# A change to a kernel

A Trainium2 kernel in raw Bass. Each change is traced through the code before it is run; then its result is given, and at the end why.

## The inputs

From the reference program:

~~~python
kernel_name = 'mk_gnn_ffn_d4_gnn_r8_c44b4f'
~~~

The reference program's inputs, by name, type and shape:

~~~text
x: float32 [1250, 512]
src: int32 [40000]
dst: int32 [40000]
edge_weight: float32 [40000]
L0_gnn_Wl0: float32 [512, 512]
L0_gnn_bl0: float32 [512]
L0_gnn_Wr0: float32 [512, 512]
L0_gnn_Wl1: float32 [512, 512]
L0_gnn_bl1: float32 [512]
L0_gnn_Wr1: float32 [512, 512]
L0_ffn_ln1_g: float32 [512]
L0_ffn_ln1_b: float32 [512]
L0_ffn_wq: float32 [512, 512]
L0_ffn_wk: float32 [512, 512]
L0_ffn_wv: float32 [512, 512]
L0_ffn_wo: float32 [512, 512]
L0_ffn_ln2_g: float32 [512]
L0_ffn_ln2_b: float32 [512]
L0_ffn_wr: float32 [512, 64]
L0_ffn_w1: float32 [64, 512, 256]
L0_ffn_b1: float32 [64, 256]
L0_ffn_w2: float32 [64, 256, 512]
L0_ffn_b2: float32 [64, 512]
L1_gnn_weight: float32 [512, 512]
L1_gnn_bias: float32 [512]
L1_ffn_gfc1_w: float32 [512, 512]
L1_ffn_gfc1_b: float32 [512]
L1_ffn_gfc2_w: float32 [8, 512]
L1_ffn_gfc2_b: float32 [8]
L1_ffn_W1: float32 [256, 512]
L1_ffn_b1: float32 [256]
L1_ffn_W2: float32 [512, 256]
L1_ffn_b2: float32 [512]
L1_ffn_ln_g: float32 [512]
L1_ffn_ln_b: float32 [512]
L1_ffn_tv_W1: float32 [8, 256, 512]
L1_ffn_tv_b1: float32 [8, 256]
L1_ffn_tv_W2: float32 [8, 512, 256]
L1_ffn_tv_b2: float32 [8, 512]
L1_ffn_tv_ln_g: float32 [8, 512]
L1_ffn_tv_ln_b: float32 [8, 512]
L2_gnn_W: float32 [3, 512, 512]
L2_gnn_b: float32 [3, 512]
L2_gnn_gamma: float32 [3, 512]
L2_gnn_beta: float32 [3, 512]
L2_ffn_Wr: float32 [512, 8]
L2_ffn_br: float32 [8]
L2_ffn_W1: float32 [8, 512, 512]
L2_ffn_b1: float32 [8, 512]
L2_ffn_W2: float32 [8, 512, 512]
L2_ffn_b2: float32 [8, 512]
L3_gnn_W: float32 [512, 512]
L3_gnn_b: float32 [512]
L3_ffn_ln1_g: float32 [512]
L3_ffn_ln1_b: float32 [512]
L3_ffn_ln2_g: float32 [512]
L3_ffn_ln2_b: float32 [512]
L3_ffn_wq: float32 [512, 512]
L3_ffn_bq: float32 [512]
L3_ffn_wk: float32 [512, 512]
L3_ffn_bk: float32 [512]
L3_ffn_wv: float32 [512, 512]
L3_ffn_bv: float32 [512]
L3_ffn_wo: float32 [512, 512]
L3_ffn_bo: float32 [512]
L3_ffn_router_w: float32 [512, 8]
L3_ffn_router_b: float32 [8]
L3_ffn_w1: float32 [8, 512, 256]
L3_ffn_b1: float32 [8, 256]
L3_ffn_w2: float32 [8, 256, 512]
L3_ffn_b2: float32 [8, 512]
~~~

## The kernel

This version passes the check below. Parts that the changes do not touch are left out, as marked.

~~~python
import concourse.bass as bass
from concourse import mybir
from contextlib import ExitStack, contextmanager
import numpy as np
N = 1250
D = 512
E = 40000
P = 125
T = N // P
C = D // 128
ET = E // P
RUN = 4
# ... lines 13 to 26 left out
class Steps:
    def __init__(self, eng, sem, base=0):
        self.eng, self.sem, self.base, self.n = eng, sem, base, 0
# ... lines 30 to 35 left out
def build_graph(nc, k, CT, WT, src_pt, dst_pt, w_pt, dst_rows, scr_minmax, scr_tab, beside):
    SLOTS = 8
    with ExitStack() as ctx:
        def sb(name, shape, dt=fp32):
            return ctx.enter_context(nc.sbuf_tensor(name, shape, dt))
        def sem(name):
            return ctx.enter_context(k.semaphore(nc, name))
# ... lines 43 to 66 left out
        with nc.Block() as block:
# ... lines 68 to 95 left out
            def _(v):
# ... lines 97 to 144 left out
                v.tensor_scalar(tl[:, 6:7], tf[:, 1:2], float(RUN), 1.0, ALU.mult, ALU.add).then_inc(lens_ready, 1)
# ... lines 146 to 166 left out
        with nc.Block() as block:
# ... lines 168 to 171 left out
            def _(v):
                def onehots(tile, nth, base):
# ... lines 174 to 178 left out
                    v.scalar_tensor_tensor(
# ... lines 180 to 183 left out
                        ALU.is_equal, ALU.mult).then_inc(onehots_ready, 1)
# ... lines 185 to 193 left out
            def _(pe):
                pe.sem_inc(onehots_used, SLOTS)
# ... lines 196 to 227 left out
            def _(act):
                act.sem_inc(window_staged, 2)
                act.sem_inc(parts_out, 4)
# ... lines 231 to 250 left out
class Kit:
    def __init__(self):
        self.names = 0
        self.used_semaphores = []
        self.lasting = None
    def name(self, base):
        self.names += 1
        return f"{base}_{self.names}"
    def gpsimd_dma_semaphore(self, nc, name):
        return self.lasting.enter_context(nc.semaphore(self.name(name)))
    @contextmanager
    def semaphore(self, nc, name):
        with nc.semaphore(name) as s:
            yield s
        self.used_semaphores.append(s)
    def clear_semaphores(self, nc):
        todo, self.used_semaphores = self.used_semaphores, []
        with nc.Block() as block:
            @block.gpsimd
# ... lines 270 to 285 stand in the diff
        def sem(name):
            return ctx.enter_context(k.semaphore(nc, k.name(name)))
        st = k.stats
        mv = sb("mean_var", [P, T, 2])
        sd = sb("std", [P, T])
        rs = sb("rstd", [P, T])
        stats, var_ready, std_ready, inv_ready = sem("stats"), sem("var_ready"), sem("std_ready"), sem("inv_ready")
# ... lines 293 to 299 stand in the diff
                    for i in range(T):
                        v.bn_stats(st[:, i, :], x[:, i, :]).then_inc(stats, 1)
                    v.wait_ge(stats, T)
                for i in range(T):
                    v.bn_aggr(mv[:, i, :], st[:, i, :]).then_inc(stats, 1)
                v.wait_ge(stats, T if have_stats else 2 * T)
                v.tensor_scalar(sd[:, :], mv[:, :, 1], eps, None, ALU.add).then_inc(var_ready, 1)
                v.wait_ge(std_ready, 1)
                v.reciprocal(rs[:, :], sd[:, :]).then_inc(inv_ready, 1)
                v.wait_ge(inv_ready, 1)
                for i in range(T):
                    v.tensor_scalar(xn[:, i, :], x[:, i, :], mv[:, i, 0:1], rs[:, i:i + 1], ALU.subtract, ALU.mult)\
                        .then_inc(rows_ready, 1)
            @block.scalar
            def _(act):
                act.wait_ge(var_ready, 1)
                act.activation(sd[:, :], sd[:, :], ACT.Sqrt).then_inc(std_ready, 1)
                if xT is not None:
                    copy_transposed(act, k, xT, transposed, copied, affine)
            if xT is not None:
                @block.tensor
                def _(pe):
                    transpose_rows(pe, k, xn, transposed, copied, rows_ready)
def transpose_rows(pe, k, xn, transposed, copied, rows_ready=None):
    g = 0
    for c0, cn in CH:
# ... lines 326 to 335 left out
def copy_transposed(act, k, xT, transposed, copied, affine=None):
    g = 0
    for c0, cn in CH:
        for c in range(C):
            act.wait_ge(transposed, g + 1)
            if affine is None:
                act.activation(xT[:, c, c0:c0 + cn], k.ps[:, g % 8, 0:cn], ACT.Copy).then_inc(copied, 1)
            else:
                act.activation(xT[:, c, c0:c0 + cn], k.ps[:, g % 8, 0:cn], ACT.Identity,
                               bias=affine[1][:, c:c + 1], scale=affine[0][:, c:c + 1]).then_inc(copied, 1)
            g += 1
def transpose_only(nc, k, xn, xT, beside=()):
    with k.semaphore(nc, k.name("loaded")) as loaded, k.semaphore(nc, k.name("transposed")) as transposed, \
            k.semaphore(nc, k.name("copied")) as copied:
# ... lines 350 to 357 left out
def load(nc, k, pairs):
    with k.semaphore(nc, k.name("loaded")) as loaded:
        with nc.Block() as block:
            @block.sync
            def _(sp):
                for dst, src in pairs:
                    sp.dma_start(dst, src).then_inc(loaded, 16)
                sp.wait_ge(loaded, 16 * len(pairs))
def stats_behind(v, k, x, i, done):
    if i:
        v.wait_ge(done, i)
        v.bn_stats(k.stats[:, i - 1, :], x[:, i - 1, :])
def rows_product(nc, k, terms, bias, finish, stats_of=None, biased=None):
    (engine, take), = finish.items()
    with k.semaphore(nc, k.name("summed")) as summed, k.semaphore(nc, k.name("taken")) as taken, \
            k.semaphore(nc, k.name("bias_added")) as bias_added:
        with nc.Block() as block:
# ... lines 375 to 383 left out
            def takes(eng):
                for i in range(T):
                    eng.wait_ge(summed, i + 1)
                    psum = k.ps[0:P, i % 8, :]
                    if bias is not None:
                        eng.tensor_tensor(biased[:, i % 2, :], psum, bias[:, :], ALU.add).then_inc(bias_added, 1)
# ... lines 390 to 400 left out
def columns_product(nc, k, terms, mchunks, take, reuse=None, beside=(), vector=None):
    with k.semaphore(nc, k.name("summed")) as summed, k.semaphore(nc, k.name("taken")) as taken, \
            k.semaphore(nc, k.name("loaded")) as loaded:
# ... lines 404 to 437 left out
def split(nc, k, pairs):
    with k.semaphore(nc, k.name("hi")) as hi_done:
# ... lines 440 to 456 left out
    S = T * D // N
    return view[:, :, :].rearrange("p t d -> p (t d)")[:, 0:S * N].rearrange("p (s n) -> p s n", s=S)
def linear_split(nc, k, lhsT, w, bias, y, matrix=None, beside=()):
    with ExitStack() as ctx:
        def sem(name):
            return ctx.enter_context(k.semaphore(nc, k.name(name)))
        summed, y_hi, taken, loaded = sem("summed"), sem("y_hi"), sem("taken"), sem("loaded")
# ... lines 464 to 470 left out
        with nc.Block() as block:
            @block.sync
            def _(sp):
# ... lines 474 to 480 left out
                for dst, src in beside:
                    sp.dma_start(dst, src).then_inc(loaded, 16)
                if beside:
                    sp.wait_ge(loaded, 16 * len(beside))
# ... lines 485 to 494 left out
            def _(act):
                for i in range(T):
# ... lines 497 to 499 left out
                    act.wait_ge(summed if bias is None else bias_added, i + 1)
                    act.activation(y[0][:, i, :], full(i), ACT.Copy).then_inc(y_hi, 1)
            @block.vector
            def _(v):
                for i in range(T):
# ... lines 505 to 508 left out
                    if bias is not None:
                        v.wait_ge(summed, i + 1)
                        v.tensor_tensor(full(i), k.ps[0:P, i % 8, :], bias[0][:, :], ALU.add).then_inc(bias_added, 1)
# ... lines 512 to 514 left out
def values(nc, k, x1, wraw, braw, V):
    with ExitStack() as ctx:
        def sb(name, shape, dt=fp32):
            return ctx.enter_context(nc.sbuf_tensor(k.name(name), shape, dt))
        wp = sb("wv_hi", [128, C, D], f32r), sb("wv_lo", [128, C, D], f32r)
        terms, parts = three_terms(x1, wp, C), [(wraw, *wp)]
# ... lines 521 to 525 left out
        split(nc, k, parts)
        if braw is not None:
            with nc.Block() as block:
                @block.vector
# ... lines 530 to 538 stand in the diff
            return ctx.enter_context(nc.sbuf_tensor(k.name(name), shape, dt))
        def sem(name):
            return ctx.enter_context(k.semaphore(nc, k.name(name)))
        def pair(name, shape):
            return sb(name + "_hi", shape, f32r), sb(name + "_lo", shape, f32r)
        wraw = room(128, (C, 128))
        wph, wpl = pair("w", [128, C, 128])
        bias = b_qk is not None
        bcol = sb("b_cols", [128, 2])
        LOADS = 32 if bias else 16
        Q1, Q2 = sb("Q_hi_twice", [128, 2, N], f32r), sb("Q_lo_max", [DH + 1, 2, N], f32r)
        K1, K2 = sb("K_hi_lo", [128, 2, N], f32r), sb("K_hi_one", [DH + 1, 2, N], f32r)
        VH, VL = pair("V", [P, T, 128])
        PT = spare(P, (2, N))
# ... lines 553 to 565 stand in the diff
        ROW = (SQ, SQ + 1, ST + 2)
        def three(pe, out, l, r, start, stop):
            pe.matmul(out, l[0], r[0], start=start, stop=False)
            pe.matmul(out, l[0], r[1], start=False, stop=False)
            return pe.matmul(out, l[1], r[0], start=False, stop=stop)
        def schedule(eng, tiles, between):
            first, second = range(HALF), range(HALF, T)
            tiles(0, 0, first, True, True)
            with eng.Fori(0, H // 2 - 1) as i:
                for j in range(2):
                    tiles(i * 2 + j, j, second, True, True)
                    between(i * 2 + j, j, bass.ds(i, 1), True, True)
                    tiles(i * 2 + (j + 1), 1 - j, first, True, True)
            tiles(H - 2, 0, second, True, False)
            between(H - 2, 0, slice(H // 2 - 1, H // 2), True, False)
            tiles(H - 1, 1, first, False, False)
            tiles(H - 1, 1, second, False, False)
            between(H - 1, 1, slice(H // 2 - 1, H // 2), False, False)
        with nc.Block() as block:
            @block.sync
            def _(sp):
                def load_weights(h, wait):
                    sp.wait_ge(w_split, wait)
                    sp.dma_start(wraw[:, :, :], w_qk[bass.ds(h, 1)].rearrange("o p c n -> p (o c) n"))\
# ... lines 590 to 598 stand in the diff
                pe.sem_inc(lo_done, 2)
                pe.wait_ge(ones_set, 5)
                def project(h, between=lambda: None, row=None):
                    pe.wait_ge(w_split, h + 2)
                    for n, (c0, cn) in enumerate(CH):
                        if row is not None and ST + n == ROW[2]:
                            pe.wait_ge(row_hi, row)
                        o = ps[:, ST + n, 0:cn]
                        for c in range(C):
                            mm = three(pe, o, (wph[:, c, :], wpl[:, c, :]), [x[:, c, c0:c0 + cn] for x in x1],
# ... lines 609 to 634 left out
                def rest_times_v(h, t):
                    pe.wait_ge(p_lo, h * T + (t + 3))
# ... lines 637 to 648 left out
                def tiles(h, j, those, has_next, has_second):
                    for t in those:
                        for n in range(3):
                            if t == 0:
                                ready = h * 9 + (12 + 3 * n) if has_next else H * 9
                                pe.wait_ge(qk_hi, ready)
                                pe.wait_ge(qk_lo, ready)
                                pe.wait_ge(row_hi, h * 3 + (n + 1))
                            score_t(h, j, t, n)
                            if has_next and n < 2:
                                score(h + 1, 1 - j, 3 * t + n)
                        if t == 1:
                            pe.wait_ge(ctx_out, h * 3 + 1)
                            pe.wait_ge(v_in, h * 2 + 2)
                        for n in range(3):
                            if t:
                                times_v(h, t - 1, n)
                            if has_next and n == 0:
                                score(h + 1, 1 - j, 3 * t + 2)
                        if t >= 2:
                            rest_times_v(h, t - 2)
                def between(h, j, chunk, has_next, has_second):
                    for n in range(3):
                        times_v(h, T - 1, n)
                    rest_times_v(h, T - 2)
                    if has_next:
                        pe.wait_ge(p_out, h * 30 + 30)
                        minus_max(h + 1)
                    rest_times_v(h, T - 1)
                    if has_second:
                        project(h + 2, row=h * 3 + 6)
# ... lines 680 to 693 left out
            def _(act):
                act.sem_inc(ctx_out, 1)
# ... lines 696 to 704 left out
                def take_projections(h, j):
                    bq, bk = bcol[0:DH, j:j + 1], bcol[DH:128, j:j + 1]
                    for n, (c0, cn) in enumerate(CH):
                        act.wait_ge(proj_done, h * 3 + (n + 1))
                        rounded(Q1[0:DH, j, c0:c0 + cn], ps[0:DH, ST + n, 0:cn], bq).then_inc(qk_hi, 1)
                        rounded(K1[0:DH, j, c0:c0 + cn], ps[DH:128, ST + n, 0:cn], bk).then_inc(qk_hi, 1)
                        rounded(K2[0:DH, j, c0:c0 + cn], ps[DH:128, ST + n, 0:cn], bk).then_inc(qk_hi, 1)
                def take_row(h, j):
                    for n, (c0, cn) in enumerate(CH):
                        act.wait_ge(row_done, h * 3 + (n + 1))
                        m = cn // P
                        act.activation(Q2[DH:DH + 1, j, c0:c0 + cn].rearrange("p (m q) -> p m q", m=m),
                                       ps[0:1, ROW[n], 0:m * (P + 1)].rearrange("p (m q) -> p m q", m=m)[:, :, 0:P],
                                       ACT.Copy).then_inc(row_hi, 1)
                def tiles(h, j, those, has_next, has_second):
                    for t in those:
                        act.wait_ge(pv_done, h * T + (max(t - 1, 0) + 1))
                        act.wait_ge(p_lo, h * T + (t + 1))
                        for n, (c0, cn) in enumerate(CH):
                            act.wait_ge(st_done, h * 30 + (3 * t + n + 1))
                            act.activation(PH[:, t % 2, c0:c0 + cn], ps[0:P, ST + n, 0:cn], ACT.Exp,
                                           scale=SCALE).then_inc(p_hi, 1)
                            act.activation(PT[:, t % 2, c0:c0 + cn], ps[0:P, ST + n, 0:cn], ACT.Exp,
                                           scale=SCALE).then_inc(p_out, 1)
# ... lines 729 to 735 stand in the diff
                    if has_next:
# ... lines 737 to 742 stand in the diff
                take_row(0, 0)
                schedule(act, tiles, between)
# ... lines 745 to 762 stand in the diff
                v.memset(VL[:, :, DH:128].bitcast(fp32), 0.0).then_inc(ones_set, 1)
                v.tensor_copy(eye[:, :], k.ident[0:P, 0:P + 1]).then_inc(ones_set, 1)
                def rest(out, psum, hi, b):
                    if bias:
                        return v.scalar_tensor_tensor(out, psum, b, hi, ALU.add, ALU.subtract)
                    return v.tensor_tensor(out, psum, hi, ALU.subtract)
                def take_projections(h, j):
                    bq, bk = bcol[0:DH, j:j + 1], bcol[DH:128, j:j + 1]
                    for n, (c0, cn) in enumerate(CH):
                        v.wait_ge(qk_hi, h * 9 + (3 * n + 3))
                        rest(K1[DH:128, j, c0:c0 + cn], ps[DH:128, ST + n, 0:cn],
                             K1[0:DH, j, c0:c0 + cn].bitcast(fp32), bk).then_inc(qk_lo, 1)
                        rest(Q2[0:DH, j, c0:c0 + cn], ps[0:DH, ST + n, 0:cn],
                             Q1[0:DH, j, c0:c0 + cn].bitcast(fp32), bq).then_inc(qk_lo, 1)
# ... lines 777 to 779 left out
                        else:
                            v.tensor_copy(Q1[DH:128, j, c0:c0 + cn], ps[0:DH, ST + n, 0:cn]).then_inc(qk_lo, 1)
# ... lines 782 to 785 left out
                def take_v(h):
                    v.tensor_copy(VH[:, :, 0:DH], Vall[:, :, bass.ds(h * DH, DH)]).then_inc(v_in, 1)
                    v.wait_ge(v_in, h * 2 + 1)
                    v.tensor_tensor(VL[:, :, 0:DH], Vall[:, :, bass.ds(h * DH, DH)], VH[:, :, 0:DH].bitcast(fp32),
# ... lines 790 to 795 left out
                            .then_inc(s_out, 1)
                def negate(h):
                    v.wait_ge(s_out, h * 30 + 30)
# ... lines 799 to 819 stand in the diff
                    if has_next:
                        negate(h + 1)
                        v.wait_ge(lo_done, h * T + (T + 2))
# ... lines 823 to 829 stand in the diff
                split_lo(1)
                for t in range(T):
                    maxima(0, t)
# ... lines 833 to 840 stand in the diff
            return ctx.enter_context(nc.sbuf_tensor(k.name(name), shape, dt))
        def sem(name):
            return ctx.enter_context(k.semaphore(nc, k.name(name)))
# ... lines 844 to 857 left out
        spare = sb("spare", [P, 2, T])
# ... lines 859 to 1032 left out
def experts(nc, k, r, rows_in, E_, F, R, tiles, func, w1, b1, w2, affine, buf, ybuf, dynamic, room=None, residual=None):
    FC = F // 128
    EPG = 2 if tiles == 1 else 1
    RING = 4
    ROUNDS = E_ // (RING * EPG)
    with ExitStack() as ctx:
        def sb(name, shape, dt=fp32):
            return ctx.enter_context(nc.sbuf_tensor(k.name(name), shape, dt))
        def sem(name):
            return ctx.enter_context(k.semaphore(nc, k.name(name)))
# ... lines 1043 to 1053 left out
        stored = [k.gpsimd_dma_semaphore(nc, "stored") for _ in range(2)]
# ... lines 1055 to 1069 left out
        def run(eng, body, after=None):
# ... lines 1071 to 1075 left out
        def run_ahead(eng, ahead, body, after=None):
# ... lines 1077 to 1100 left out
        with nc.Block() as block:
# ... lines 1102 to 1110 left out
            def _(pool):
# ... lines 1112 to 1117 left out
                def store(i, u, g):
                    for s in range(2):
                        pool.wait_ge(y_out[s], u + 2)
                        pool.dma_start(ybuf[rows_of(u, s), :], yb[:, s, :]).then_inc(stored[s], 16)
                    for s in range(2):
                        pool.wait_ge(stored[s], u * 16 + 16)
                        pool.sem_inc(yb_free[s], 1)
                run(pool, store)
            @block.tensor
            def _(pe):
                for g in range(RING):
                    pe.sem_inc(w_used[g], 1)
                for s in range(2):
                    pe.sem_inc(turned[s], 1)
                    pe.sem_inc(xT_out[s], 1)
# ... lines 1133 to 1162 left out
            def _(act):
# ... lines 1164 to 1174 left out
                def hidden(i, u, g):
                    for s in range(2):
                        act.wait_ge(h_done[s], u + 1)
                        for m in range(FC):
                            act.activation(hT[:, s, m, :], ps[:, 4 * s + 1, R * m:R * m + R], func,
                                           bias=b1s[:, g * EPG + second(s), m:m + 1]).then_inc(h_out[s], 1)
# ... lines 1181 to 1192 left out
            def _(v):
                v.sem_inc(y_out[0], 1)
                v.sem_inc(y_out[1], 1)
                if residual is not None:
                    x, res = residual
                    v.tensor_tensor(x[:, :, :], x[:, :, :], res[:, :, :], ALU.add)
                def affine_rows(u, parity, used):
                    for s in range(2):
# ... lines 1201 to 1204 left out
                        else:
                            for c in range(C):
                                last = v.tensor_scalar(xbT[:, s, parity, c, :], ps[:, 4 * s, R * c:R * c + R],
                                                       affine[0][:, c:c + 1], affine[1][:, c:c + 1], ALU.mult,
                                                       ALU.add)
                            last.then_inc(xT_out[s], 1)
# ... lines 1211 to 1216 left out
def combine(nc, k, r, x, b2, ybuf, E_, out=None):
    with ExitStack() as ctx:
        Y = ctx.enter_context(nc.sbuf_tensor(k.name("Y"), [P, 4, D], fp32))
        got = [k.gpsimd_dma_semaphore(nc, "got") for _ in range(4)]
        used, summed, taken, stored = (ctx.enter_context(k.semaphore(nc, k.name(n)))
                                       for n in ("y_used", "summed", "taken", "stored"))
        K_ = r.topk
        with nc.Block() as block:
            if out is not None:
                @block.sync
                def _(sp):
                    for t in range(T):
                        sp.wait_ge(used, K_ * (t + 1))
# ... lines 1230 to 1232 left out
            def _(pool):
                for n in range(K_ * T):
                    t, c = n // K_, n % K_
                    if n >= 4:
                        pool.wait_ge(used, n - 3)
# ... lines 1238 to 1248 left out
            def _(v):
                for t in range(T):
# ... lines 1251 to 1253 left out
                    for c in range(K_):
                        n = t * K_ + c
                        v.wait_ge(got[n % 4], 16 * (n // 4 + 1))
                        v.scalar_tensor_tensor(x[:, t, :], Y[:, n % 4, :], r.gate[:, c, t:t + 1], x[:, t, :],
                                               ALU.mult, ALU.add).then_inc(used, 1)
                        v.wait_ge(used, n + 1)
class Routing:
    def __init__(self, nc, k, ctx, E_, topk, cap):
        self.topk = topk
        blocks = None if cap else E_ + N // (2 * P) - 1
        self.max_blocks = blocks
        self.rows = E_ * cap if cap else blocks * 2 * P
        self.spare0 = self.rows
        self.put = ctx.enter_context(nc.sbuf_tensor(k.name("put"), [P, 2, T], u32))
        self.get = ctx.enter_context(nc.sbuf_tensor(k.name("get"), [P, 2, T], u32))
        self.gate = ctx.enter_context(nc.sbuf_tensor(k.name("gate"), [P, 2, T], fp32))
# ... lines 1270 to 1277 stand in the diff
        self.used += size
        assert self.used <= self.flat.shape[1]
        return piece if len(shape) == 1 else piece.rearrange("p (a b) -> p a b", a=shape[0])
def rowtiles(ap):
    return ap.rearrange("(t p) n -> p t n", p=P)
def kchunks(ap):
    return ap.rearrange("(c p) n -> p c n", p=128)
def row(ap):
    return ap.rearrange("(o n) -> o n", o=1)
def pair_of(nc, k, ctx, name, shape):
    return [ctx.enter_context(nc.sbuf_tensor(k.name(name + part), shape, f32r)) for part in ("_hi", "_lo")]
def l0_gnn(nc, k, a, x, matrix):
    with ExitStack() as ctx:
        def sb(name, shape):
            return ctx.enter_context(nc.sbuf_tensor(k.name(name), shape, fp32))
        hT = sb("hT", [128, C, N])
        wl, wr, bl = sb("wl", [128, C, D]), sb("wr", [128, C, D]), sb("bl", [P, D])
        biased = sb("biased", [P, 2, D])
        G, u = pair_of(nc, k, ctx, "G", [P, T, N]), pair_of(nc, k, ctx, "u", [P, T, D])
        def weights(l):
            return [(wl[:, :, :], kchunks(a[f"L0_gnn_Wl{l}T"])), (wr[:, :, :], kchunks(a[f"L0_gnn_Wr{l}T"])),
                    (bl[:, :], a[f"L0_gnn_bl{l}"].partition_broadcast(P))]
        norm_rows(nc, k, x, x, hT, beside=weights(0))
        linear_split(nc, k, hT, wl, None, u, (matrix, G, matrix_slabs(x)))
        rows_product(nc, k, three_terms(G, u, T) + [(hT, wr, C)], bl, relu_rows(x), biased=biased)
        transpose_only(nc, k, x, hT, beside=weights(1))
        linear_split(nc, k, hT, wl, None, u, beside=in_two(x, rowtiles(a["x"])))
        rows_product(nc, k, three_terms(G, u, T) + [(hT, wr, C)], bl, add_relu(x), x, biased)
def relu_rows(x):
# ... lines 1307 to 1321 stand in the diff
            room = Room(Gf)
            ctxT, Vplace = room(128, (C, N)), room(128, (T, D))
# ... lines 1324 to 1339 stand in the diff
        norm_rows(nc, k, res, yn, xnT, (g2, b2), have_stats=True,
                  beside=in_two(x, rowtiles(x_spill)) + [(b2r[:, :], a[pre + "b2"]), (wr[:, :, :], kchunks(a[pre + ("router_w" if bias else "wr")]))]
                  + ([(br[:, :], row(a[pre + "router_b"]))] if bias else []))
        r = Routing(nc, k, ctx, E_, 2, cap)
        route(nc, k, xnT, wr, br[:, :] if bias else None, E_, 2, cap, keep_last, r)
        R = 78 if cap == 78 else P
        experts(nc, k, r, yn, E_, F, R, 1 if R == cap else 2, func, a[pre + "w1_p"], a[pre + "b1_p"], a[pre + "w2"],
                (g2, b2), buf, ybuf, False, Room(Gf), (x, res))
        combine(nc, k, r, x, b2r[:, :], ybuf, E_, out)
def graph_layer(nc, k, x, w_dram, b_dram, matrix, inner_bias, finish):
    with ExitStack() as ctx:
        def sb(name, shape):
            return ctx.enter_context(nc.sbuf_tensor(k.name(name), shape, fp32))
        xT, w, b = sb("xT", [128, C, N]), sb("w", [128, C, D]), sb("b", [P, D])
        with nc.sbuf_tensor(k.name("xn"), [P, T, D], fp32) as xn:
            norm_rows(nc, k, x, xn, xT, beside=[(w[:, :, :], kchunks(w_dram)), (b[:, :], b_dram.partition_broadcast(P))])
        G, y = pair_of(nc, k, ctx, "G", [P, T, N]), pair_of(nc, k, ctx, "y", [P, T, D])
        if inner_bias:
            with nc.sbuf_tensor(k.name("slabs"), [P, 1, N], fp32) as slabs, \
                    nc.sbuf_tensor(k.name("biased"), [P, 2, D], fp32) as biased:
# ... lines 1360 to 1365 left out
def l2_gnn(nc, k, a, x, matrix):
    with ExitStack() as ctx:
        def sb(name, shape):
            return ctx.enter_context(nc.sbuf_tensor(k.name(name), shape, fp32))
        def sem(name):
            return ctx.enter_context(k.semaphore(nc, k.name(name)))
        xT, w = sb("xT", [128, C, N]), sb("w", [128, C, D])
# ... lines 1373 to 1377 left out
        with nc.sbuf_tensor(k.name("xn"), [P, T, D], fp32) as xn:
# ... lines 1379 to 1381 left out
        for l in range(3):
            steps, var_ready, std_ready, scale_ready = sem("steps"), sem("var"), sem("std"), sem("scale_ready")
            linear_split(nc, k, xT, w, None, h, (matrix, G, slabs) if l == 0 else None)
            columns_product(nc, k, three_terms(h, G, T), C, lambda act, m, ch, n, psum:
                            act.activation(xT[:, m, ch[0]:ch[0] + ch[1]], psum, ACT.Identity,
                                           bias=cols[:, 0, l, m:m + 1]),
                            beside=weights(l + 1) if l < 2 else ())
# ... lines 1389 to 1434 left out
def l2_ffn(nc, k, a, x, buf, ybuf):
    E_, F = 8, 512
    with ExitStack() as ctx:
        def sb(c_, name, shape):
            return c_.enter_context(nc.sbuf_tensor(k.name(name), shape, fp32))
        xn, xT = sb(ctx, "xn", [P, T, D]), sb(ctx, "xT", [128, C, N])
        b2r, wr, br = sb(ctx, "b2r", [E_, D]), sb(ctx, "wr", [128, C, E_]), sb(ctx, "br", [1, E_])
        norm_rows(nc, k, x, xn, xT, have_stats=True, beside=[(wr[:, :, :], kchunks(a["L2_ffn_Wr"])), (br[:, :], row(a["L2_ffn_br"])),
                                            (b2r[:, :], a["L2_ffn_b2"])])
# ... lines 1444 to 1447 left out
def l1_ffn(nc, k, a, x):
    E_, F, FC = 8, 256, 2
    with ExitStack() as ctx:
        def sb(c_, name, shape):
            return c_.enter_context(nc.sbuf_tensor(k.name(name), shape, fp32))
        def sem(name):
            return ctx.enter_context(k.semaphore(nc, k.name(name)))
        xn, xT, hT = sb(ctx, "xn", [P, T, D]), sb(ctx, "xT", [128, C, N]), sb(ctx, "hT", [128, FC, N])
        W1m, W2m = sb(ctx, "W1m", [128, C, F]), sb(ctx, "W2m", [128, FC, D])
        biased = sb(ctx, "biased", [P, 2, D])
# ... lines 1458 to 1547 left out
        norm_rows(nc, k, xn, xn, have_stats=True)
# ... lines 1549 to 1556 left out
def finish_graph(nc, k, CT, WT, W, w_spill, ah_spill, mean_spill):
    with ExitStack() as ctx:
        def sb(name, shape):
            return ctx.enter_context(nc.sbuf_tensor(k.name(name), shape, fp32))
        def sem(name):
            return ctx.enter_context(k.semaphore(nc, k.name(name)))
# ... lines 1563 to 1568 left out
        with nc.Block() as block:
# ... lines 1570 to 1616 left out
            def _(v):
# ... lines 1618 to 1624 left out
                v.reciprocal(mc[:, :], cols[:, 2, :]).then_inc(cols_ready, 1)
                v.wait_ge(root_done, 1)
                v.reciprocal(dc[:, :], cols[:, 1, :]).then_inc(cols_ready, 1)
        diag = sb("diag", [P, T, P])
        PIECE = 2
        with nc.Block() as block:
            @block.sync
            def _(sp):
# ... lines 1633 to 1638 left out
                sp.wait_ge(spilled, 32 + 64 * (T // PIECE))
            @block.vector
            def _(v):
# ... lines 1642 to 1648 left out
                for t0 in range(0, T, PIECE):
# ... lines 1650 to 1652 left out
                    v.wait_ge(scaled, t0 + PIECE)
# ... lines 1654 to 1656 left out
                    for t in range(t0, t0 + PIECE):
                        v.tensor_tensor(CT[:, t, :], CT[:, t, :], rc[:, :], ALU.mult).then_inc(averaged, 1)
# ... lines 1659 to 1661 left out
def program(nc, a, out):
    k = Kit()
    with ExitStack() as ctx:
        k.lasting = ctx
        k.ps = ctx.enter_context(nc.psum_tensor("ps", [128, 8, 512], fp32))
        k.stats = ctx.enter_context(nc.sbuf_tensor("row_stats", [P, T, 6], fp32))
# ... lines 1668 to 1672 left out
        x128 = ctx.enter_context(nc.sbuf_tensor("x", [128, T, D], fp32))
        x = x128[0:P]
        start_done = ctx.enter_context(k.semaphore(nc, "start_done"))
        def scratch(name, shape, dt=fp32):
            return nc.dram_tensor(name, shape, dt).ap()
        w_spill, ah_spill, mean_spill = (scratch(n, (N, N)) for n in ("w_spill", "ah_spill", "mean_spill"))
        NB0, NB3 = 64 * 78, 8 * 250
        NB2 = 12 * 250
# ... lines 1681 to 1687 stand in the diff
            load(nc, k, [(k.ident[:, :], a["c_ident"]), (k.tri[:, :], a["c_tri"])])
            with nc.Block() as block:
                @block.vector
                def _(v):
# ... lines 1692 to 1694 left out
            zeros = c2.enter_context(nc.sbuf_tensor("zeros", [128, 2 * D], fp32))
# ... lines 1696 to 1699 left out
            def beside(sp):
                spill_rows(sp, x, rowtiles(a["x"]), start_done)
                n = 32
                for b, rows in ((buf0, NB0), (buf3, NB3), (buf2, NB2)):
# ... lines 1704 to 1709 left out
            CT = c2.enter_context(nc.sbuf_tensor("CT", [P, T, N], fp32))
            WT = c2.enter_context(nc.sbuf_tensor("WT", [P, T, N], fp32))
            build_graph(nc, k, CT, WT, a["src_pt"], a["dst_pt"], a["w_pt"], a["dst_rows"], scr1, scr2, beside)
            W = c2.enter_context(nc.sbuf_tensor("W", [P, T, N], fp32))
            finish_graph(nc, k, CT, WT, W, w_spill, ah_spill, mean_spill)
# ... lines 1715 to 1721 stand in the diff
        k.clear_semaphores(nc)
        l2_gnn(nc, k, a, x, ah_spill)
        k.clear_semaphores(nc)
        l2_ffn(nc, k, a, x, buf2, buf2)
# ... lines 1726 to 1732 stand in the diff
    def heads(w):
        return w.reshape(C, 128, 8, 64).transpose(2, 1, 0, 3)
    def columns(b):
        return b.reshape(-1, 128).T
# ... lines 1737 to 1750 left out
    for pre, names in (("L0_ffn_", ("wv", "wo", "wr", "w2", "b2")),
                       ("L3_ffn_", ("wv", "wo", "bo", "bv", "router_w", "router_b", "w2", "b2"))):
# ... lines 1753 to 1788 left out
~~~

## The check

Each version is built for the chip and then run in the instruction-level simulator with its race detector on. The run must end, and the outputs must be finite and agree with the reference within bounds. A version can fail by a data race, a semaphore race, a deadlock, NaN or inf, wrong values, a read of memory that it has not written, or a refusal by the build. The simulator fills memory that was never written with NaN and refuses most reads of bytes that still belong to an earlier tile. The race detector takes semaphore waits and drains, with what follows from them, as order. Queue order serves between TensorE's matmuls and transposes, except in the row-tile case below; on another engine it does not order a compute instruction's write after an earlier compute instruction's read, whatever the distance. It also counts as data races, when nothing orders them, two engines on one PSUM bank and 32-partition quadrant, reads included; two matmuls from different row tiles of one tiling mode into one bank and quadrant; and two Pool instructions in which different Q7 cores both read or both write the same 16 partitions, the cores being counted from each operand's start partition. A wait on an engine's compute instruction covers its earlier compute instructions. Most reads of SBUF or PSUM bytes last written under another tensor's name are refused, padding included.

## Change 1, to the kernel above

~~~diff
--- before.py
+++ after.py
@@ -270,16 +270,18 @@
             def _(pool):
                 for s in todo:
                     pool.sem_clear(s)
-def loads_beside(block, sem, pairs):
+def loads_beside(block, sem, pairs, later=()):
     if pairs:
         @block.sync
         def _(sp):
+            for dst, src, done in later:
+                sp.dma_start(dst, src).then_inc(done, 16)
             for dst, src in pairs:
                 sp.dma_start(dst, src).then_inc(sem, 16)
             sp.wait_ge(sem, 16 * len(pairs))
 def in_two(dst, src):
     return [(dst[0:120], src[0:120]), (dst[120:P], src[120:P])]
-def norm_rows(nc, k, x, xn, xT=None, affine=None, eps=1e-5, beside=(), have_stats=False):
+def norm_rows(nc, k, x, xn, xT=None, affine=None, eps=1e-5, beside=(), have_stats=False, later=()):
     with ExitStack() as ctx:
         def sb(name, shape, dt=fp32):
             return ctx.enter_context(nc.sbuf_tensor(k.name(name), shape, dt))
@@ -293,7 +295,7 @@
         rows_ready, transposed, copied = sem("rows_ready"), sem("transposed"), sem("copied")
         loaded = sem("loaded")
         with nc.Block() as block:
-            loads_beside(block, loaded, beside)
+            loads_beside(block, loaded, beside, later)
             @block.vector
             def _(v):
                 if not have_stats:
@@ -530,9 +532,9 @@
                 def _(v):
                     v.memset(one[:, :, :].bitcast(fp32), 1.0)
         rows_product(nc, k, terms, None, copy_rows(V))
-def attention(nc, k, x1, w_qk, b_qk, Vall, ctxT, room, spare):
+def attention(nc, k, x1, w_qk, b_qk, Vall, ctxT, room, spare, spare_free, late_loads, sums_dram):
     H, DH = 8, 64
-    HALF, PIECE = 5, 250
+    HALF = 5
     SCALE = DH ** -0.5
     with ExitStack() as ctx:
         def sb(name, shape, dt=fp32):
@@ -553,13 +555,15 @@
         PH, PL = pair("probs", [P, 2, N])
         eye = sb("eye_r", [P, P + 1], f32r)
         cu = room(128, (N,))
-        inv = room(DH, (2, PIECE))
+        sums = sb("sums", [P, 2, T])
+        INV = ((0, 600, room(DH, (600,))), (600, N - 600, sb("inv", [DH, N - 600])[:, :]))
         mx, mr, negm = sb("mx", [P, T, 3]), sb("mr", [P, T]), sb("negm", [P, T + 1], f32r)
         w_in, w_hi, w_split, ones_set = sem("w_in"), sem("w_hi"), sem("w_split"), sem("ones_set")
         proj_done, v_in, s_done, row_done = sem("proj_done"), sem("v_in"), sem("s_done"), sem("row_done")
         st_done, pv_done, qk_hi, row_hi = (sem(n) for n in ("st_done", "pv_done", "qk_hi", "row_hi"))
         s_out, p_out, qk_lo, ctx_out = (sem(n) for n in ("s_out", "p_out", "qk_lo", "ctx_out"))
         negm_ready, inv_ready, norm_out = (sem(n) for n in ("negm_ready", "inv_ready", "norm_out"))
+        sums_in, inv_in, late_in, cu_ready = (sem(n) for n in ("sums_in", "inv_in", "late_in", "cu_ready"))
         max_steps, p_hi, p_lo, lo_done = sem("max_steps"), sem("p_hi"), sem("p_lo"), sem("lo_done")
         ps = k.ps
         ACC, ST, SQ = 0, 3, 6
@@ -590,9 +594,28 @@
                         .then_inc(w_in, 16)
                     if bias:
                         sp.dma_start(bcol[:, bass.ds(h % 2, 1)], b_qk[bass.ds(h, 1)].rearrange("o p n -> p (o n)")).then_inc(w_in, 16)
+                def turn_sums(h):
+                    sp.wait_ge(ctx_out, h * 3 + 4)
+                    sp.dma_start(sums_dram[0:1, :], cu[DH:DH + 1, :]).then_inc(sums_in, 16)
+                    sp.wait_ge(sums_in, h * 32 + 16)
+                    sp.dma_start(sums[:, 0, :], sums_dram[0, :].rearrange("(p q) -> p q", p=P)).then_inc(sums_in, 16)
+                    sp.wait_ge(inv_ready, h + 1)
+                    sp.dma_start(sums_dram[1, :].rearrange("(p q) -> p q", p=P), sums[:, 1, :]).then_inc(inv_in, 16)
+                    sp.wait_ge(inv_in, h * 48 + 16)
+                    for c0, cn, inv in INV:
+                        sp.dma_start(inv[:, :], sums_dram[1, c0:c0 + cn].partition_broadcast(DH)).then_inc(inv_in, 16)
                 load_weights(0, 1)
-                with sp.Fori(1, H) as h:
-                    load_weights(h, h + 1)
+                sp.wait_ge(spare_free, 32)
+                for dst, src in late_loads:
+                    sp.dma_start(dst, src).then_inc(late_in, 16)
+                load_weights(1, 2)
+                load_weights(2, 3)
+                with sp.Fori(0, H - 3) as h:
+                    load_weights(h + 3, h + 4)
+                    turn_sums(h)
+                with sp.Fori(H - 3, H) as h:
+                    turn_sums(h)
+                sp.wait_ge(late_in, 16 * len(late_loads))
             @block.tensor
             def _(pe):
                 pe.sem_inc(pv_done, 1)
@@ -729,7 +752,7 @@
                         if t == HALF and has_second:
                             split_hi(h + 2, h * 3 + 6)
                 def between(h, j, chunk, has_next, has_second):
-                    act.wait_ge(norm_out, h * HALF + 1)
+                    act.wait_ge(norm_out, h * 2 + 2)
                     act.wait_ge(lo_done, h * T + (T + 2))
                     for n, (c0, cn) in enumerate(CH):
                         act.activation(cu[:, c0:c0 + cn], ps[:, ACC + n, 0:cn], ACT.Copy).then_inc(ctx_out, 1)
@@ -737,6 +760,7 @@
                         take_row(h + 1, 1 - j)
                     if has_second:
                         take_projections(h + 2, j)
+                act.wait_ge(spare_free, 32)
                 for h in range(2):
                     split_hi(h, 3 if h else None)
                     take_projections(h, h)
@@ -745,18 +769,31 @@
             @block.gpsimd
             def _(pool):
                 pool.sem_inc(p_lo, 2)
+                pool.sem_inc(norm_out, 2)
                 def remainder(h, t):
                     pool.wait_ge(p_out, h * 30 + (3 * t + 3))
                     pool.wait_ge(lo_done, h * T + (t + 1))
                     pool.tensor_tensor(PL[:, t % 2, :], PT[:, t % 2, :], PH[:, t % 2, :].bitcast(fp32), ALU.subtract)\
                         .then_inc(p_lo, 1)
-                with pool.Fori(0, H) as h:
-                    for t in range(T):
+                def normalise(h, j, chunk):
+                    pool.wait_ge(inv_in, h * 48 + 48)
+                    pool.sem_inc(cu_ready, 1)
+                    for c0, cn, inv in INV:
+                        pool.tensor_tensor(ctxT[DH * j:DH * j + DH, chunk, c0:c0 + cn].rearrange("p o n -> p (o n)"),
+                                           cu[0:DH, c0:c0 + cn], inv[:, :], ALU.mult).then_inc(norm_out, 1)
+                last = []
+                def tiles(h, j, those, has_next, has_second):
+                    for t in those:
                         remainder(h, t)
+                        if last and t == HALF - 1:
+                            normalise(*last[0])
+                def between(h, j, chunk, has_next, has_second):
+                    last[:] = [(h, j, chunk)]
+                schedule(pool, tiles, between)
+                normalise(*last[0])
             @block.vector
             def _(v):
                 v.sem_inc(w_split, 1)
-                v.sem_inc(norm_out, 1)
                 v.memset(K2[DH:DH + 1, :, :].bitcast(fp32), 1.0).then_inc(ones_set, 1)
                 v.memset(negm[:, :].bitcast(fp32), 0.0).then_inc(ones_set, 1)
                 v.memset(VH[:, :, DH:128].bitcast(fp32), 1.0).then_inc(ones_set, 1)
@@ -799,21 +836,16 @@
                     v.tensor_reduce(mr[:, :], mx[:, :, :], AX.X, ALU.max).then_inc(max_steps, 1)
                     v.wait_ge(max_steps, h + 1)
                     v.tensor_scalar(negm[:, 0:T], mr[:, :], -1.0, None, ALU.mult).then_inc(negm_ready, 1)
-                def finish(h, j, chunk, m):
-                    if m == 0:
-                        v.wait_ge(ctx_out, h * 3 + 4)
-                    c0 = PIECE * m
-                    v.reciprocal(inv[:, m % 2, :], cu[DH:128, c0:c0 + PIECE]).then_inc(inv_ready, 1)
-                    v.wait_ge(inv_ready, h * HALF + (m + 1))
-                    v.tensor_tensor(ctxT[DH * j:DH * j + DH, chunk, c0:c0 + PIECE].rearrange("p o n -> p (o n)"),
-                                    cu[0:DH, c0:c0 + PIECE], inv[:, m % 2, :], ALU.mult).then_inc(norm_out, 1)
+                def invert(h):
+                    v.wait_ge(sums_in, h * 32 + 32)
+                    v.reciprocal(sums[:, 1, :], sums[:, 0, :]).then_inc(inv_ready, 1)
                 last = []
                 def tiles(h, j, those, has_next, has_second):
                     for t in those:
                         if has_next:
                             maxima(h + 1, t)
-                        if last and t < HALF:
-                            finish(*last[0], t)
+                        if last and t == 2:
+                            invert(*last[0])
                         if t == HALF and has_second:
                             split_lo(h + 2)
                 def between(h, j, chunk, has_next, has_second):
@@ -823,7 +855,7 @@
                         take_v(h + 1)
                     if has_second:
                         take_projections(h + 2, j)
-                    last[:] = [(h, j, chunk)]
+                    last[:] = [(h,)]
                 take_v(0)
                 split_lo(0)
                 take_projections(0, 0)
@@ -833,8 +865,7 @@
                 negate(0)
                 take_projections(1, 1)
                 schedule(v, tiles, between)
-                for m in range(HALF):
-                    finish(*last[0], m)
+                invert(*last[0])
 def route(nc, k, yT, wr, br, E_, topk, cap, keep_last, r):
     with ExitStack() as ctx:
         def sb(name, shape, dt=fp32):
@@ -1270,8 +1301,8 @@
         self.gateT = ctx.enter_context(nc.sbuf_tensor(k.name("gateT"), [E_, N], fp32))
         self.tab = ctx.enter_context(nc.sbuf_tensor(k.name("tab"), [1, 2, E_], i32))
 class Room:
-    def __init__(self, tile):
-        self.flat, self.used = tile[:, :, :].rearrange("p a b -> p (a b)"), 0
+    def __init__(self, tile, used=0):
+        self.flat, self.used = tile[:, :, :].rearrange("p a b -> p (a b)"), used
     def __call__(self, partitions, shape):
         size = int(np.prod(shape))
         piece = self.flat[0:partitions, self.used:self.used + size]
@@ -1307,15 +1338,17 @@
     return {"vector": lambda v, i, total: v.tensor_scalar(x[:, i, :], total, 0.0, None, ALU.max)}
 def add_relu(x):
     return {"vector": lambda v, i, psum: v.scalar_tensor_tensor(x[:, i, :], psum, 0.0, x[:, i, :], ALU.max, ALU.add)}
-def transformer(nc, k, a, x128, pre, E_, F, cap, func, keep_last, buf, ybuf, x_spill, out=None):
+def transformer(nc, k, a, x128, pre, E_, F, cap, func, keep_last, buf, ybuf, x_spill, sums_dram, out=None):
     with ExitStack() as ctx:
         def sb(c_, name, shape):
             return c_.enter_context(nc.sbuf_tensor(k.name(name), shape, fp32))
         x = x128[0:P]
+        x_out = ctx.enter_context(k.semaphore(nc, k.name("x_out")))
         Gf = sb(ctx, "room", [128, T, N])
         res = sb(ctx, "res", [P, T, D])
         g1, b1, g2, b2 = (sb(ctx, n, [128, C]) for n in ("g1", "b1", "g2", "b2"))
-        norm_rows(nc, k, x, res, have_stats=True, beside=in_two(rowtiles(x_spill), x) + [(g1[:, :], a[pre + "ln1_g_c"]), (b1[:, :], a[pre + "ln1_b_c"]),
+        norm_rows(nc, k, x, res, have_stats=True, later=[(to, what, x_out) for to, what in in_two(rowtiles(x_spill), x)],
+                  beside=[(g1[:, :], a[pre + "ln1_g_c"]), (b1[:, :], a[pre + "ln1_b_c"]),
                                          (g2[:, :], a[pre + "ln2_g_c"]), (b2[:, :], a[pre + "ln2_b_c"])])
         bias = pre + "bo" in a
         with ExitStack() as c2:
@@ -1324,16 +1357,18 @@
             wv, bv = Vplace[:, 0:C, :], Vplace[0:1, C:C + 1, :] if bias else None
             pair = pair_of(nc, k, c2, "x", [128, C, N])
             spare = Room(x128)
-            wo, bo, biased = spare(128, (C, D)), spare(P, (1, D))[:, 0, :], sb(c2, "biased", [P, 2, D])
+            wo, bo = spare(128, (C, D)), spare(P, (1, D))[:, 0, :]
+            biased = Room(x128, spare.used)(P, (2, D))
             with ExitStack() as c3:
                 xn = sb(c3, "xn", [P, T, D])
                 norm_rows(nc, k, res, xn, ctxT, (g1, b1),
-                          beside=[(wv, kchunks(a[pre + "wv"])), (wo[:, :, :], kchunks(a[pre + "wo"]))]
-                          + ([(bv[:, 0, :], row(a[pre + "bv"])), (bo[:, :], a[pre + "bo"].partition_broadcast(P))]
-                             if bias else []))
+                          beside=[(wv, kchunks(a[pre + "wv"]))]
+                          + ([(bv[:, 0, :], row(a[pre + "bv"]))] if bias else []))
             split(nc, k, [(ctxT, *pair)])
             values(nc, k, pair, wv, bv, Vplace[0:P])
-            attention(nc, k, pair, a[pre + "wqk"], a[pre + "bqk"] if bias else None, Vplace[0:P], ctxT, room, spare)
+            attention(nc, k, pair, a[pre + "wqk"], a[pre + "bqk"] if bias else None, Vplace[0:P], ctxT, room, spare, x_out,
+                      [(wo[:, :, :], kchunks(a[pre + "wo"]))]
+                      + ([(bo[:, :], a[pre + "bo"].partition_broadcast(P))] if bias else []), sums_dram)
             rows_product(nc, k, [(ctxT, wo, C)], bo if bias else None, add_rows(res), res, biased)
         yn, xnT = sb(ctx, "yn", [P, T, D]), sb(ctx, "xnT", [128, C, N])
         b2r, wr, br = sb(ctx, "b2r", [E_, D]), sb(ctx, "wr", [128, C, E_]), sb(ctx, "br", [1, E_])
@@ -1681,7 +1716,7 @@
         buf0, buf3, buf2 = (scratch("buf0", (NB0 + 2 * N, D)), scratch("buf3", (NB3 + 2 * N, D)),
                             scratch("buf2", (NB2, D)))
         yb0, yb3 = scratch("yb0", (NB0, D)), scratch("yb3", (NB3, D))
-        x_spill = scratch("x_spill", (N, D))
+        x_spill, sums_dram = scratch("x_spill", (N, D)), scratch("sums", (2, N))
         scr1, scr2 = scratch("scr_minmax", (2, ET)), scratch("scr_tab", (NW, 4), i32)
         with ExitStack() as c2:
             k.tri = c2.enter_context(nc.sbuf_tensor("tri", [128, 128], fp32))
@@ -1715,7 +1750,7 @@
         k.clear_semaphores(nc)
         l0_gnn(nc, k, a, x, mean_spill)
         k.clear_semaphores(nc)
-        transformer(nc, k, a, x128, "L0_ffn_", 64, 256, 78, ACT.Gelu_apprx_tanh, False, buf0, yb0, x_spill)
+        transformer(nc, k, a, x128, "L0_ffn_", 64, 256, 78, ACT.Gelu_apprx_tanh, False, buf0, yb0, x_spill, sums_dram)
         k.clear_semaphores(nc)
         graph_layer(nc, k, x, a["L1_gnn_weight"], a["L1_gnn_bias"], w_spill, False, add_rows(x))
         l1_ffn(nc, k, a, x)
@@ -1726,7 +1761,7 @@
         k.clear_semaphores(nc)
         graph_layer(nc, k, x, a["L3_gnn_W"], a["L3_gnn_b"], ah_spill, True, add_relu(x))
         k.clear_semaphores(nc)
-        transformer(nc, k, a, x128, "L3_ffn_", 8, 256, 250, ACT.Gelu, True, buf3, yb3, x_spill, out)
+        transformer(nc, k, a, x128, "L3_ffn_", 8, 256, 250, ACT.Gelu, True, buf3, yb3, x_spill, sums_dram, out)
 def layouts(inputs):
     import numpy as _np
     a = {n: _np.asarray(v) for n, v in inputs.items()}
~~~

### Trace

1. Hunks in order.
- `loads_beside`, `norm_rows`: new `later` DMAs, issued first on SP, each signalling the semaphore given with it, not waited on in the block.
- `attention`: new arguments; `PIECE` removed.
- `inv` replaced by `sums` [125,2,10] and `INV` (600 columns from `room`, 650 in a new tile); semaphores `sums_in`, `inv_in`, `late_in`, `cu_ready`.
- SP: `turn_sums`, late loads of `wo` and `bo`, reordered weight loads.
- ACT: `norm_out` wait becomes `h * 2 + 2`; new wait on `spare_free`.
- Pool: seeds `norm_out`, gains `normalise`, runs `schedule`.
- Vector: `finish` replaced by `invert`.
- `Room` gains `used`.
- `transformer`: the spill of `x` signals `x_out`; `biased` moves into `x128`.
- `program`: DRAM scratch `sums` (2, 1250).

2. Can `x128` be overwritten before the spill has read it? The two spill DMAs of `in_two` bring `x_out` to 32. SP runs `sp.wait_ge(spare_free, 32)` before the late loads into `wo` and `bo`. `PT = spare(P, (2, N))` is written by ACT's Exp, which follows `act.wait_ge(spare_free, 32)`. `biased` is written in `rows_product` after attention. The reload from `x_spill` comes later still, on SP. Blocks in between touch `res`, `xn`, `ctxT`, `pair` and `Vplace`, none in `x128`. `wo` is read after `sp.wait_ge(late_in, ...)` ends the SP stream. Closed.

3. Space and names. `x128` holds 5120 floats per partition: `wo` 2048, `bo` 512, `PT` 2500, total 5060. `biased` starts at 2560, takes 1024 and aliases `PT` under the same tensor; `PT` is dead after the block. `Gf` holds 12500: 5000 + 5120 + 512 + 1250 + 600 = 12482, inside the assert. SBUF gains 2600 + 80 bytes and loses the 4096 of `biased`, so it shrinks.

4. `norm_out`. Pool seeds 2 and each `normalise` adds 2, one per `INV` piece. ACT before overwriting `cu` for head h needs `h * 2 + 2`: head 0 needs 2 (seed), head 1 needs 4 (normalise 0 complete), head 7 needs 16 (normalise 0 to 6). Pool's reads of `cu` therefore precede ACT's next write.

5. `turn_sums` counts. `ctx_out` is seeded 1 and gains 3 per head, so `h * 3 + 4` means `cu` of head h is whole: 4, 13, 25 for heads 0, 3, 7. `sums_in` gains 32 per head: SP waits 16 + 32h before the second DMA, Vector waits 32 + 32h. `inv_in` gains 16 + 2·16 = 48: SP waits 48h + 16, Pool 48h + 48. Could increments of head h+1 satisfy a wait of head h? Its first DMA needs `ctx_out` 3h + 7, which needs `norm_out` 2h + 4, which follows Pool's wait on 48h + 48. No two heads overlap on either semaphore.

6. Reuse across heads. `sums[:, 0]` of head h+1 is written after that chain, which includes `inv_ready` h+1, so after the reciprocal read it. `sums[:, 1]` is rewritten by `invert(h+1)` after `sums_in`, which follows SP's wait at 48h + 16, the end of the DMA that read it. `sums_dram[0]` is rewritten after SP saw `inv_ready`. `sums_dram[1]` and both `inv` pieces are rewritten only after normalise h completed. The SP read of `cu[64:65]` precedes ACT's next write through `sums_in`, `inv_ready`, `inv_in` and `norm_out`. Each byte of `sums` and `inv` is written before its first read, and 125 × 10 = 1250 maps back to column order.

7. Do `last` and the loop agree? Before the loop `tiles(0, first)` has no `last`. The traced body is: `tiles(2i, second)`, `between(2i)`, `tiles(2i+1, first)`, `tiles(2i+1, second)`, `between(2i+1)`, `tiles(2i+2, first)`. Both `t == 2` and `t == HALF - 1 = 4` lie in `first`, so each head is inverted and normalised inside the same trip: i = 0 handles heads 0 and 1, i = 2 heads 4 and 5. Head 6 is handled in `tiles(7, first)`, head 7 after `schedule`. All eight are covered, once each.

8. Deadlock. SP order: load 0, 1, 2, then load 3, turn 0, load 4, turn 1, up to load 7, turn 4, then turns 5 to 7. Load h+3 needs `w_split` h+4, that is `split_lo(h+2)`, issued in `tiles(h, t=5)`. That precedes `between(h)` and needs weights h+2, loaded before turn h−1. For heads 0 to 5, `invert(h)` sits at t = 2 of head h+1 behind `maxima(h+2, 2)`, whose own wait is on PE. Pool blocks at t = 4 of head h+1 on `inv_in`, a chain through SP and Vector that needs nothing later from Pool. No cycle appears in the printed waits; the bodies of `split_hi`, `split_lo` and `maxima` are left out.

9. The new Pool instructions and their neighbours. `normalise` writes `ctxT[DH * j:DH * j + DH, ...]` and reads `cu[0:DH]` and `inv[:, :]`. The Trainium skill, GPSIMD Engine Reference, states that core k owns 16 partitions and that consecutive Pool instructions are no barrier between cores. All operands are fp32 in SBUF and both inputs start at partition 0. For j = 1 the output starts at 64; counted from that start, cores 0 to 3 write partitions 64 to 127.

10. Do different cores write the same 16 partitions unordered? `remainder` writes `PL` from partition 0 over 125 partitions, so core 4 writes 64 to 79 and core 7 writes 112 to 124. For head 1, `remainder(2, 4)` is followed by `normalise(1, 1, ...)`, in which core 0 writes 64 to 79. Between them stand `pool.wait_ge(inv_in, 96)` and the sequencer increment of `cu_ready`. The chain behind `inv_in` 96 runs through `ctx_out` 7 and `invert(1)` at Vector's t = 2 of head 2. With PE waiting `p_lo` h·10 + t + 1 in `rest_times_v(h, t − 2)`, that chain reaches no further than the first remainders of head 2, never `remainder(2, 4)`. No wait on `p_lo` stands before the multiply.

11. The instruction after it. `remainder(2, 5)` waits `p_out` 78 and `lo_done` 26. Those come from ACT and PE tile steps, and ACT waits `norm_out` only in `between(2)`, later. Core 4 again writes 64 to 79 with no wait on `norm_out`. `cu_ready` is incremented but no printed line waits on it, and it could not signal completion of `remainder`. For j = 0 cores 0 to 3 take partitions 0 to 63 in both instructions, reads included, so head 0 is clean. Heads 1, 3 and 5 each carry the pair.

12. Weighing. Counts, space, buffer reuse and ordering of the DMAs close in steps 2 to 8. A build refusal of the output at partition 64 is possible but rests on no printed rule; the Trainium skill does not say. The unordered Pool pair of steps 10 and 11 matches the check's rule on different Q7 cores writing the same 16 partitions, on every schedule. The forecast is a data race in the first `transformer`, at `normalise` of head 1.

Verdict before the run: it fails with a data race (chance of passing: 17 in 100).

### Result

The version failed with a data race.

~~~text
RaceCondition: Serialization hazard (Pool instruction with Q7 core 4 writing SBUF partitions 64-79 then Pool instruction with Q7 core 0 writing SBUF partitions 64-79): the earlier instruction is Pool instruction #34 and engine Pool is only synchronized with Pool instructions through #32 when the current instruction issues; two Q7 cores both reading, or both writing, the same 16 SBUF partitions at the same time can corrupt data and hang the Pool engine (seen on trn2 hardware). Make the Pool engine wait for the earlier instruction's completion before it issues the current one.
Earlier instruction:
I-6962 :  PL TensorTensor wait:S[lo_done_151]>=R[Pool_tmp_6959] out=[dt.float32r@probs_lo_118_set:[[2500, 125], [1, 1250]]] in=[dt.float32@x_set+2560:[[5120, 125], [1, 1250]], dt.float32@probs_hi_117_set:[[2500, 125], [1, 1250]]] op=AluOpType.subtract  update:S[p_lo_150]++1
Current instruction:
I-6969 :  PL TensorTensor out=[dt.float32@room_70_set:R[Pool_tmp_6974][[12500, 64], [1, 600]]] in=[dt.float32@room_70_set+10632:[[12500, 64], [1, 600]], dt.float32@room_70_set+11882:[[12500, 64], [1, 600]]] op=AluOpType.mult  update:S[norm_out_143]++1
~~~

## Trying a fix

Steps 10 and 11 found this: the message's core 4 is `remainder` writing `probs_lo`, its core 0 `normalise` writing `room_70` from partition 64. Pool must wait on `p_lo` before each `normalise`, the last included, and on `norm_out` after it; both already count exactly these instructions.

~~~diff
--- before.py
+++ after.py
@@ -782,4 +782,5 @@
                         pool.tensor_tensor(ctxT[DH * j:DH * j + DH, chunk, c0:c0 + cn].rearrange("p o n -> p (o n)"),
                                            cu[0:DH, c0:c0 + cn], inv[:, :], ALU.mult).then_inc(norm_out, 1)
+                    pool.wait_ge(norm_out, h * 2 + 4)
                 last = []
                 def tiles(h, j, those, has_next, has_second):
@@ -787,8 +788,10 @@
                         remainder(h, t)
                         if last and t == HALF - 1:
+                            pool.wait_ge(p_lo, h * T + (t + 3))
                             normalise(*last[0])
                 def between(h, j, chunk, has_next, has_second):
                     last[:] = [(h, j, chunk)]
                 schedule(pool, tiles, between)
+                pool.wait_ge(p_lo, H * T + 2)
                 normalise(*last[0])
             @block.vector
~~~

With seed 2, `p_lo` reaches h·10 + t + 3 after `remainder(h, t)`, and 82 before the final `normalise`. `norm_out` reaches 2h + 4 after `normalise(h)`, 18 at the end. Each wait names earlier Pool work only, so none can close a cycle, and both directions of the pair are ordered for every odd head. Space is unchanged. The remaining risk is another fault behind the first, in the new DMA chain or in left-out lines. Chance of passing: 86 in 100.

The patched version passed the check.

The run confirms that the pair is ordered in the simulator; the patched version was not run on a chip. The patch cures the fault and gives up only Pool's overlap around `normalise`, at even heads too, where both instructions use the same cores. No run tested each of the three waits alone. "the last included" is too strong: by step 11's count head 7 is not at risk, and its wait of 82 likely repeats an order that left-out lines give.

## Why change 1 failed

The deciding rule comes from the check and the message: where different Q7 cores both read or both write the same 16 partitions in two Pool instructions, the later one may issue only after a wait that covers the completion of the earlier one, directly or through other engines, or after an explicit drain of Pool. The Trainium skill, GPSIMD Engine Reference, says consecutive Pool instructions are no barrier between cores. The message says such overlap can corrupt data and hang the Pool engine, as seen on trn2 hardware. Before the change the multiply ran on Vector, and Pool's loop held only `remainder`, always from partition 0.

The trace in hindsight. Step 10 decided it. Step 11's second pair, multiply then `remainder`, is what the patched version's `norm_out` wait closes; the failing run stopped before reaching it. Step 11 is right to leave out head 7, although `normalise` after `schedule` follows `remainder(7, 9)` with `j = 1`: its `inv_in` wait lies behind ACT's `lo_done` wait of 82 in `between(7)`, and so, with likely one `lo_done` increment per `rest_times_v` (those lines are left out), behind PE's `p_lo` wait of 82, which covers all 80 remainders. Step 8 rested on left-out bodies; the passing run bears out that there is no deadlock. The runs also settle step 12's doubt: the build accepted the output at partition 64.

To carry over. When Pool instructions with operands that start at different partitions can be in flight together, map cores to 16-partition groups from each operand's start. Where different cores both read or both write one group, check that a wait, direct or through other engines, or an explicit drain of Pool covers the completion of the earlier instruction before the later one issues, for the instructions before and after the one that is added.
